# A change to a kernel

A Trainium2 kernel in raw Bass. Each change is traced through the code before it is run; then its result is given, and at the end why.

## The inputs

From the reference program:

~~~python
kernel_name = 'mk_flamingo_gated_d2_seqx_r4_8895c2'
~~~

The reference program's inputs, by name, type and shape:

~~~text
x: float32 [16, 128, 512]
ctx_2048: float32 [16, 128, 512]
g_xattn: float32 [2]
g_ffn: float32 [2]
L0_xattn_Wh: float32 [4, 128, 128]
L0_xattn_wg_w: float32 [512, 512]
L0_xattn_wo_w: float32 [512, 512]
L0_xattn_gn_gamma: float32 [512]
L0_xattn_gn_beta: float32 [512]
L0_ffn_gate_w: float32 [512, 8]
L0_ffn_w1: float32 [8, 512, 256]
L0_ffn_b1: float32 [8, 256]
L0_ffn_w2: float32 [8, 256, 512]
L0_ffn_b2: float32 [8, 512]
L0_ffn_shared_w1: float32 [512, 512]
L0_ffn_shared_b1: float32 [512]
L0_ffn_shared_w2: float32 [512, 512]
L0_ffn_shared_b2: float32 [512]
L1_xattn_ln_w: float32 [512]
L1_xattn_ln_b: float32 [512]
L1_xattn_wq: float32 [2048, 512]
L1_xattn_wq_scale: float32 []
L1_xattn_q_in_scale: float32 [512]
L1_xattn_wqx: float32 [2048, 512]
L1_xattn_wqx_scale: float32 []
L1_xattn_qx_in_scale: float32 [512]
L1_xattn_wk: float32 [1024, 512]
L1_xattn_wk_scale: float32 []
L1_xattn_k_in_scale: float32 [512]
L1_xattn_wv: float32 [1024, 512]
L1_xattn_wv_scale: float32 []
L1_xattn_v_in_scale: float32 [512]
L1_xattn_w_kv_x: float32 [2048, 512]
L1_xattn_qln_w: float32 [128]
L1_xattn_qln_b: float32 [128]
L1_xattn_kln_w: float32 [128]
L1_xattn_kln_b: float32 [128]
L1_xattn_qxln_w: float32 [128]
L1_xattn_qxln_b: float32 [128]
L1_xattn_kxln_w: float32 [128]
L1_xattn_kxln_b: float32 [128]
L1_xattn_wproj: float32 [512, 4096]
L1_xattn_proj_w_scale: float32 []
L1_xattn_proj_in_scale: float32 []
L1_xattn_proj_smooth: float32 [4096]
L1_ffn_W_up: float32 [512, 512]
L1_ffn_W_down: float32 [512, 512]
L1_ffn_W_gate: float32 [8, 512]
L1_ffn_W_expert: float32 [512, 512]
~~~

## The kernel

This version passes the check below. Parts that the changes do not touch are left out, as marked.

~~~python
import numpy as np
import concourse.bass as bass
from concourse import mybir
from contextlib import ExitStack, contextmanager
FP32 = mybir.dt.float32
F32R = mybir.dt.float32r
BF16 = mybir.dt.bfloat16
F16 = mybir.dt.float16
I16 = mybir.dt.int16
U32 = mybir.dt.uint32
ALU = mybir.AluOpType
ACT = mybir.ActivationFunctionType
AX = mybir.AxisListType
P = 128
B = 16
D = 512
KT = D // P
C = 4
J = B // C
# ... lines 20 to 26 left out
QH = 4
QG = 2
# ... lines 29 to 45 left out
def ramp(b):
    return bass.ds(b * P, P)
# ... lines 48 to 57 left out
def tile_statistics(nc, env, dve, stats, count, tiles, done=0):
# ... lines 59 to 63 left out
def three_products(nc, out, a_hi, a_lo, b_hi, b_lo, first, last):
    nc.tensor.matmul(out, a_hi, b_hi, start=first, stop=False)
    nc.tensor.matmul(out, a_hi, b_lo, start=False, stop=False)
    return nc.tensor.matmul(out, a_lo, b_hi, start=False, stop=last)
# ... lines 68 to 77 left out
        self.nc, self.env, self.rows, self.lo, self.hi, self.hs = nc, env, rows, lo, hi, hs
# ... lines 79 to 150 left out
    def at(self, i, delay):
        if not isinstance(i, int):
            return None
        n, rest = divmod(i - LATE_FIRST - delay, LATE_EVERY)
        return n if rest == 0 and 0 <= n < self.count else None
# ... lines 156 to 200 left out
class Retention:
# ... lines 202 to 205 left out
        self.nc, self.env = nc, env
        def at(name, kb, shape, dt=FP32):
            return mem.at("a_" + name, kb, shape, dt)
# ... lines 209 to 224 left out
        self.xn = [at(f"xn{i}", 112 + 8 * i, [P, J, D]) for i in range(2)]
        self.cT = [at(f"cT{i}", 128 + 8 * i, [P, J, KT, P]) for i in range(2)]
        self.pT = at("pT", 144, [P, KT, CW])
# ... lines 228 to 233 left out
    def sync(self, sp):
        env, dram = self.env, self.env.dram
# ... lines 236 to 249 left out
        for c in range(C):
            if c >= 2:
                sp.wait_ge(self.s_ps, c - 1)
# ... lines 253 to 258 left out
        nc, env = self.nc, self.env
# ... lines 260 to 266 left out
    def tensor(self, pe):
        nc, env = self.nc, self.env
        bank = env.bank
# ... lines 270 to 299 left out
        def scored(c):
# ... lines 301 to 308 left out
            last.then_inc(self.s_ps, 1)
# ... lines 310 to 325 left out
    def scalar(self, act):
        nc, env = self.nc, self.env
        bank = env.bank
# ... lines 329 to 337 left out
        nc.scalar.activation(env.gate_tanh[:], env.par[:, 0:4], ACT.Tanh).then_inc(self.tanh, 1)
# ... lines 339 to 346 left out
        for c in range(C):
            for h in range(KT):
                act.wait_ge(self.p_ps, c * KT + h + 1)
                if c:
                    act.wait_ge(self.s_ps, c)
                nc.scalar.activation(self.pT[:, h, :], bank[h][:], ACT.Copy).then_inc(self.p_sb, 1)
# ... lines 353 to 363 left out
    def vector(self, dve):
        nc, env = self.nc, self.env
        bank, v = env.bank, nc.vector
        def statistics(c):
            if c:
                dve.wait_ge(self.x_in[c], 16)
            else:
                for j in range(J):
                    dve.wait_ge(self.tile_in[j], 16)
                    v.bn_stats(env.st[:, j, :], env.x_res[:, j, :]).then_inc(self.stats, 1)
# ... lines 374 to 377 left out
        def normalise(c):
# ... lines 379 to 383 left out
            for j in range(J):
                t = c * J + j
                v.tensor_scalar(self.xn[c % 2][:, j, :], env.x_res[:, t, :], env.mv[:, t, 0:1], env.rstd[:, t:t + 1],
                                ALU.subtract, ALU.mult).then_inc(self.normed, 1)
# ... lines 388 to 394 left out
        def added(c):
            dve.wait_ge(self.s_ps, c + 1)
# ... lines 397 to 420 left out
        def half_constants():
# ... lines 422 to 438 left out
            v.tensor_tensor(env.k_w[:], env.col("head_wb", 2), env.sigma[:, 2:3], ALU.mult).then_inc(steps, 1)
# ... lines 440 to 446 left out
        v.tensor_tensor(self.m[1][:], bank[7][:].rearrange("p (h n) -> p h n", h=KT), self.m[0][:].bitcast(FP32),
                        ALU.subtract).then_inc(self.m_split, 1)
# ... lines 449 to 462 left out
        v.tensor_tensor(self.wo[1][:], self.wo_raw[:], self.wo[0][:].bitcast(FP32), ALU.subtract).then_inc(self.wo_lo, 1)
# ... lines 464 to 474 left out
class Values:
    A = ("u_ps", "u_sb", "o_ps", "o_in", "stat", "aggr", "eps_in", "root", "recip", "y_n", "t_ps", "y_T", "z_in", "hi_in",
         "lo_in", "out_ps", "x_in", "final")
    def __init__(self, nc, env, mem, sems, re, so):
        self.nc, self.env, self.re, self.so = nc, env, re, so
        def at(name, kb, shape, dt=FP32):
            return mem.at("v_" + name, kb, shape, dt)
        (self.u_ps, self.u_sb, self.o_ps, self.o_in, self.stat, self.aggr, self.eps_in, self.root, self.recip, self.y_n,
         self.t_ps, self.y_T, self.z_in, self.hi_in, self.lo_in, self.out_ps, self.x_in, self.final) = sems
# ... lines 484 to 488 left out
        self.st, self.mv = at("st", 157.25, [P, J, 6]), at("mv", 157.375, [P, J, 2])
# ... lines 490 to 514 left out
    def gpsimd(self, pool):
        so = self.so
        self.nc.gpsimd.memset(so.mhalf[:], -0.5).then_inc(so.ve_in, 1)
        pool.wait_ge(so.ve_in, 1)
# ... lines 519 to 525 left out
    def tensor(self, pe):
        nc, env, re, so = self.nc, self.env, self.re, self.so
        bank = env.bank
# ... lines 529 to 554 left out
        def turned(c):
            pe.wait_ge(self.y_n, c * J + J)
            for f in range(KT):
# ... lines 558 to 560 left out
                last.then_inc(self.t_ps, 1)
# ... lines 562 to 584 left out
    def scalar(self, act):
        nc, env = self.nc, self.env
        bank = env.bank
# ... lines 588 to 601 left out
        def turned(c):
            for f in range(KT):
                act.wait_ge(self.t_ps, c * KT + f + 1)
# ... lines 605 to 623 left out
    def vector(self, dve):
        nc, env, re, so = self.nc, self.env, self.re, self.so
        bank, v, st, mv = env.bank, nc.vector, self.st, self.mv
        def headed(c):
# ... lines 628 to 631 left out
            for j in range(J):
                v.bn_aggr(mv[:, j, :], st[:, j, :]).then_inc(self.aggr, 1)
            dve.wait_ge(self.aggr, c * J + J)
            v.tensor_scalar(self.va[:], mv[:, :, 1], GN_EPS, None, ALU.add).then_inc(self.eps_in, 1)
# ... lines 636 to 638 left out
            for j in range(J):
                if c:
                    dve.wait_ge(self.t_ps, c * KT)
                v.tensor_scalar(self.yn[:, j, :], self.o_sb[:, j, :], mv[:, j, 0:1], self.rs[:, j:j + 1],
                                ALU.subtract, ALU.mult).then_inc(self.y_n, 1)
        def turned(c):
# ... lines 645 to 651 left out
            for f in range(KT):
                dve.wait_ge(self.hi_in, c * KT + f + 1)
                v.tensor_tensor(self.z_lo[c % 2][:, f, :], self.z[:, f, :], self.z_hi[c % 2][:, f, :].bitcast(FP32),
                                ALU.subtract).then_inc(self.lo_in, 1)
        def projected(c):
            if c == 1:
                dve.wait_ge(self.y_n, C * J)
            if c == 2:
                dve.wait_ge(self.t_ps, C * KT)
                so.normalise(dve, 1, range(J))
            for j in range(J):
# ... lines 663 to 677 left out
                if c == 3 and j == 2:
                    dve.wait_ge(self.x_in, c * J + j + 1)
                    for t in range(c * J, c * J + J - 1):
                        v.bn_stats(env.st[:, t, :], env.x_res[:, t, :]).then_inc(self.final, 1)
# ... lines 682 to 712 left out
class Route:
# ... lines 714 to 719 left out
    def place(self, nc, ctx, mem):
        self.gT = mem.at("r_gT", 164, [P, CW], F32R)
        self.b2 = mem.at("r_b2", 166, [P, D], F32R)
        self.tok_in, self.word_in, self.b1_in, self.b2_in, self.gT_in = (
            ctx.enter_context(nc.semaphore("r_" + n)) for n in ("tok_in", "word_in", "b1_in", "b2_in", "gT_in"))
# ... lines 725 to 730 left out
class Sorting:
    N = SLOTS_N
    def __init__(self, nc, env, ctx, mem, xT, route, units):
        self.nc, self.env, self.xT, self.route, self.units = nc, env, xT, route, units
        at = [78.0]
        def sb(name, shape, dt=FP32):
            kb = at[0]
            at[0] += -(-int(np.prod(shape[1:])) // 8) * 32 / KB
            return mem.at("r_" + name, kb, shape, dt)
        self.xn = [mem.at(f"r_xn{c}", 88 + 8 * c, [P, J, D]) for c in range(C)]
# ... lines 741 to 767 left out
        (self.wg_in, self.wg_hi, self.wg_lo, self.normed, self.turned, self.hi_in, self.lo_in,
         self.lps, self.lsb, self.tps, self.lg_in, self.dif_in, self.e1_in, self.made, self.pad_in, self.scan_in, self.sort_ps,
         self.at_in, self.b2_raw_in, self.b2_hi_in, self.g_in, self.gtp, self.steps, self.gate_steps,
         self.ve_in, self.rs_in) = (
             ctx.enter_context(nc.semaphore("r_" + n)) for n in (
# ... lines 773 to 799 left out
    def row_factors(self, pool, c):
        nc, s = self.nc, slice(c * J, c * J + J)
        nc.gpsimd.tensor_scalar(self.ve[:], self.env.mv[:, s, 1], 1.0, LN_EPS, ALU.mult, ALU.add).then_inc(self.ve_in, 1)
        pool.wait_ge(self.ve_in, c + 2)
        nc.gpsimd.tensor_tensor(self.env.rstd[:, s], self.ve[:], self.mhalf[:], ALU.pow).then_inc(self.rs_in, 1)
# ... lines 805 to 816 left out
    def gate_low(self, pool):
        pool.wait_ge(self.wg_hi, 1)
        self.nc.gpsimd.tensor_tensor(self.wg[:, :, LOW:LOW + E], self.wg_raw[:, :, 0:E], self.wg[:, :, 0:E].bitcast(FP32),
                                     ALU.subtract).then_inc(self.wg_lo, 1)
    def normalise(self, dve, c, js):
        env = self.env
        dve.wait_ge(self.rs_in, c + 1)
        for j in js:
            t = c * J + j
            self.nc.vector.tensor_scalar(self.xn[c][:, j, :], env.x_res[:, t, :], env.mv[:, t, 0:1], env.rstd[:, t:t + 1],
                                         ALU.subtract, ALU.mult).then_inc(self.normed, 1)
# ... lines 828 to 839 left out
    def low(self, dve, c):
        for k in range(KT):
            dve.wait_ge(self.hi_in, c * KT + k + 1)
            self.nc.vector.tensor_tensor(self.xT[1][:, ck_lo(c, k)], self.env.bank[k][:],
                                         self.xT[0][:, ck(c, k)].bitcast(FP32), ALU.subtract).then_inc(self.lo_in, 1)
# ... lines 845 to 878 left out
        nc, env = self.nc, self.env
        bank, ident = env.bank, env.ident
# ... lines 881 to 915 left out
        nc, env = self.nc, self.env
# ... lines 917 to 921 left out
        nc, env = self.nc, self.env
# ... lines 923 to 937 left out
        nc, env = self.nc, self.env
        act.wait_ge(self.gtp, 1)
        nc.scalar.activation(self.route.gT[:], env.bank[7][:], ACT.Copy).then_inc(self.route.gT_in, 1)
    def vector(self, dve, sh):
        nc, env, route, N = self.nc, self.env, self.route, self.N
        v = nc.vector
        bank, cols, oh, eos = env.bank, self.cols, self.oh, self.eos
# ... lines 945 to 965 left out
        v.tensor_tensor(self.dif[:], self.top[:, :, 1], self.top[:, :, 0], ALU.subtract).then_inc(self.dif_in, 1)
# ... lines 967 to 996 left out
        v.tensor_tensor(self.begin[:], end, self.tiles[0][:, 4:], ALU.subtract).then_inc(steps, n_.one())
# ... lines 998 to 1048 left out
    def gates(self, dve):
        nc, env, route = self.nc, self.env, self.route
# ... lines 1051 to 1070 left out
        v.tensor_tensor(gpad[:, :, :, 2 * (E + 1):2 * (E + 1) + E], self.gsum[:].rearrange(spread, c=C), g_hi,
                        ALU.subtract).then_inc(self.g_in, 1)
        dve.wait_ge(self.b2_hi_in, 1)
        v.tensor_tensor(self.b2_lo[:], self.b2_raw[:], self.b2_hi[:].bitcast(FP32), ALU.subtract).then_inc(steps, n_.one())
# ... lines 1075 to 1090 left out
SLOTS = (80, 0, 16, 32, 48)
# ... lines 1092 to 1094 left out
    def at(self, name, kb, shape, dt=FP32):
        return self.nc.alloc_sbuf_tensor_at(name, shape, dt, offset=self.base + int(kb * KB))
class UnitWeights:
    def __init__(self, nc, env, ctx, mem):
        self.nc, self.env = nc, env
# ... lines 1100 to 1106 left out
        self.experts_in, self.raw_in0, self.raw_in1, self.hi_in, self.lo_in = (
            ctx.enter_context(nc.semaphore("u_" + n)) for n in ("experts_in", "raw_in0", "raw_in1", "hi_in", "lo_in"))
# ... lines 1109 to 1125 left out
class Routed:
# ... lines 1127 to 1129 left out
        self.nc, self.env, self.units, self.ready, self.route, self.so = nc, env, units, ready, route, sorting
# ... lines 1131 to 1184 left out
    def down(self, pe, s):
# ... lines 1186 to 1188 left out
        if s >= 2:
            pe.wait_ge(self.y_in, s - 1)
# ... lines 1191 to 1210 left out
    def scalar(self, act):
        nc, env = self.nc, self.env
# ... lines 1213 to 1228 left out
        def y_out(s):
# ... lines 1230 to 1232 left out
            nc.scalar.activation(self.y[s % 2][:], env.bank[6 + s % 2][:], ACT.Copy).then_inc(self.y_in, 1)
# ... lines 1234 to 1250 left out
        nc, env = self.nc, self.env
# ... lines 1252 to 1268 left out
    def sync(self, sp):
# ... lines 1270 to 1273 left out
        for s in range(SLOTS_N):
            sp.wait_ge(self.y_in, s + 1)
# ... lines 1276 to 1286 left out
class SharedAndQuantised:
    FS = 2 * HT
    def __init__(self, nc, env, ctx, mem, xT, units, hidden, ready, routed, n2, route, so):
        self.nc, self.env, self.xT, self.units, self.hid, self.ready, self.ro, self.route = (
            nc, env, xT, units, hidden, ready, routed, route)
# ... lines 1292 to 1294 left out
        self.xn = mem.at("z_xn", 136, [P, J, D])
# ... lines 1296 to 1301 left out
        (self.h_ps, self.h_in, self.lo_in, self.y_ps, self.x_in, self.stats, self.chain, self.n2_in, self.normed,
         self.turned, self.copied, self.y_in, self.clamped, self.whole, self.q_in, stored0, stored1) = (
             ctx.enter_context(nc.semaphore("z_" + n)) for n in (
# ... lines 1305 to 1325 left out
        nc, env = self.nc, self.env
        act.wait_ge(self.h_ps, self.FS)
        bank, bias = env.bank[self.FIRST_BANKS[f]], env.col("b1", 2 * E + f)
        nc.scalar.activation(self.h0[:, f, :], bank[:], ACT.Gelu, bias=bias)
        nc.scalar.activation(self.h0_hi[:, f, :], bank[:], ACT.Gelu, bias=bias).then_inc(self.h_in, 1)
    def first_low(self, dve, f):
        dve.wait_ge(self.h_in, f + 1)
        self.nc.vector.tensor_tensor(self.h0_lo[:, f, :], self.h0[:, f, :], self.h0_hi[:, f, :].bitcast(FP32),
                                     ALU.subtract).then_inc(self.lo_in, 1)
    def hidden(self, pe, c, fs):
        nc, env = self.nc, self.env
# ... lines 1337 to 1349 left out
        nc, env = self.nc, self.env
# ... lines 1351 to 1369 left out
    def turn(self, pe, c):
        nc, env = self.nc, self.env
        pe.wait_ge(self.normed, c * J + J)
        for k in range(KT):
            if c:
                pe.wait_ge(self.y_in, (c * KT - KT + k + 1) * 4)
            else:
                pe.wait_ge(self.ro.y_in, SLOTS_N)
# ... lines 1378 to 1393 left out
        nc, env = self.nc, self.env
# ... lines 1395 to 1401 left out
    def scaled(self, act, c, k, vs=range(4)):
        nc, env = self.nc, self.env
# ... lines 1404 to 1412 left out
        for v in vs:
            nc.scalar.activation(self.y[n % 2][:, v * CW:(v + 1) * CW], source, ACT.Identity,
                                 scale=env.qa[:, v * KT + k:v * KT + k + 1],
                                 bias=env.qb[:, v * KT + k:v * KT + k + 1]).then_inc(self.y_in, 1)
# ... lines 1417 to 1452 left out
        nc, env = self.nc, self.env
# ... lines 1454 to 1466 left out
    def low(self, dve, c, f):
# ... lines 1468 to 1470 left out
        nc.vector.tensor_tensor(self.hid.h_lo[u][:, i, :], self.hid.h[u][:, i, :],
                                self.hid.h_hi[u][:, i, :].bitcast(FP32), ALU.subtract).then_inc(self.lo_in, 1)
    def added(self, dve, c, j):
        nc, env = self.nc, self.env
# ... lines 1475 to 1477 left out
        nc.vector.scalar_tensor_tensor(env.x_res[:, t, :], env.bank[2 + j % 2][:], env.gate_tanh[:, 2:3],
                                       env.x_res[:, t, :], ALU.mult, ALU.add).then_inc(self.x_in, 1)
    def combine(self, dve, c, j):
        nc, env = self.nc, self.env
# ... lines 1482 to 1489 left out
    def statistics(self, dve, c, j):
        nc, env = self.nc, self.env
        t = c * J + j
        dve.wait_ge(self.x_in, t + 1)
        nc.vector.bn_stats(env.st[:, t, :], env.x_res[:, t, :]).then_inc(self.stats, 1)
        dve.wait_ge(self.stats, 2 * t + 1)
        nc.vector.bn_aggr(env.mv[:, t, :], env.st[:, t, :]).then_inc(self.stats, 1)
    def normalise(self, dve, c):
        nc, env = self.nc, self.env
# ... lines 1499 to 1501 left out
        for j in range(J):
            t = c * J + j
            nc.vector.tensor_scalar(self.xn[:, j, :], env.x_res[:, t, :], env.mv[:, t, 0:1], env.rstd[:, t:t + 1],
                                    ALU.subtract, ALU.mult).then_inc(self.normed, 1)
    def rounded(self, dve, c, k):
# ... lines 1507 to 1510 left out
        dve.wait_ge(self.y_in, n * 4 + 4)
# ... lines 1512 to 1571 left out
        nc, env = self.nc, self.env
# ... lines 1573 to 1580 left out
class Dense:
    STEPS = 7 + J
    def __init__(self, nc, env, ctx, mem, home, late, wp_in, a_ps, e_in, x_in, mhalf):
        self.nc, self.env, self.late = nc, env, late
        self.wp_in, self.a_ps, self.e_in, self.rows_in, self.mhalf = wp_in, a_ps, e_in, x_in, mhalf
        def at(name, kb, shape, dt=FP32):
            return mem.at("d_" + name, kb, shape, dt)
        kv, kvx, wq, wqx, spare = (SLOTS[h] for h in home)
        self.raw, self.w = {}, {}
        for name, hi, lo, n in (("gate1", 149, 147, P), ("up", spare, spare + 8, D), ("down", 139, 131, D),
                                ("expert", kv, kv + 8, D)):
            self.raw[name] = at("raw_" + name, lo, [P, KT, n])
            self.w[name] = [at(f"{name}_hi", hi, [P, KT, n], F32R), at(f"{name}_lo", lo, [P, KT, n], F32R)]
        self.hi, self.lo = ([at(f"xT_{n}{c}", kb + 8 * i, [P, KT, CW], F32R) for c, kb in enumerate((kvx, wq, wqx, 64))]
                            for i, n in enumerate(("hi", "lo")))
        self.xn = [at(f"xn{i}", kb, [P, J, D]) for i, kb in enumerate((151, 160))]
        self.h_hi, self.h_lo = (at("h_" + n, 96 + 8 * i, [P, KT, CW], F32R) for i, n in enumerate(("hi", "lo")))
        self.lgT = [at(f"lgT{i}", 168 + 2 * i, [P, CW]) for i in range(2)]
        self.lg, self.top = (at(n, kb, [P, B, 8]) for n, kb in (("lg", 159.5), ("top", 172)))
        self.dif, self.e1, self.s1, self.g0, self.g1, self.ve = (at(n, 159 + i / 16, [P, B]) for i, n in enumerate(
            ("dif", "e1", "s1", "g0", "g1", "ve")))
        (self.w_in, self.whi, self.wlo, self.stats, self.rstd_in, self.normed, self.turned, self.hi_in, self.lo_in,
         self.gate_ps, self.gate_out, self.gates, self.h_ps, self.hhi, self.hlo, self.rows_ps, self.added,
         self.out_in) = ctx.enter_context(cleared_semaphores(nc, ["d_" + n for n in (
             "w_in", "whi", "wlo", "stats", "rstd_in", "normed", "turned", "hi_in", "lo_in", "gate_ps", "gate_out", "gates",
             "h_ps", "hhi", "hlo", "rows_ps", "added", "out_in")]))
        self.n = {"up": 1, "down": 2, "gate1": 3, "expert": 4}
        self.bank = env.bank
# ... lines 1609 to 1620 left out
    def sync(self, sp):
# ... lines 1622 to 1624 left out
        for t in range(B):
            sp.wait_ge(self.added, self.shared_row(t))
            sp.dma_start(self.env.dram["out"][t], self.env.x_res[:, t, :]).then_inc(self.out_in, 16)
# ... lines 1628 to 1630 left out
        last = self.nc.scalar.activation(self.w[name][0][:, a:b, :], self.raw[name][:, a:b, :], ACT.Copy)
        if b == KT:
            last.then_inc(self.whi, 1)
    def low(self, dve, name, a, b):
# ... lines 1635 to 1637 left out
        if name == "gate1":
            self.nc.vector.tensor_tensor(hi[:, :, LOW:LOW + E], self.raw[name][:, :, 0:E], hi[:, :, 0:E].bitcast(FP32),
                                         ALU.subtract).then_inc(self.wlo, 1)
            return
        last = self.nc.vector.tensor_tensor(lo[:, a:b, :], self.raw[name][:, a:b, :], hi[:, a:b, :].bitcast(FP32),
                                            ALU.subtract)
        if b == KT:
            last.then_inc(self.wlo, 1)
    def statistics(self, dve, tiles):
        for t in tiles:
            dve.wait_ge(self.rows_in, 3 * B + t + 1)
            self.nc.vector.bn_stats(self.env.st[:, t, :], self.env.x_res[:, t, :]).then_inc(self.stats, 1)
    def aggregate(self, dve, c):
        dve.wait_ge(self.stats, c * 2 * J + J)
        for t in range(c * J, c * J + J):
            self.nc.vector.bn_aggr(self.env.mv[:, t, :], self.env.st[:, t, :]).then_inc(self.stats, 1)
    def rstd(self, pool, c):
        nc, env, s = self.nc, self.env, slice(c * J, c * J + J)
        pool.wait_ge(self.stats, c * 2 * J + 2 * J)
        nc.gpsimd.tensor_scalar(self.ve[:, s], env.mv[:, s, 1], 1.0, LN_EPS, ALU.mult, ALU.add).then_inc(self.rstd_in, 1)
        pool.wait_ge(self.rstd_in, 2 * c + 1)
        nc.gpsimd.tensor_tensor(env.rstd[:, s], self.ve[:, s], self.mhalf[:, 0:J], ALU.pow).then_inc(self.rstd_in, 1)
    def normalise(self, dve, c, js):
        env = self.env
        dve.wait_ge(self.rstd_in, 2 * c + 2)
        if c == 1:
            dve.wait_ge(self.a_ps, 2 * Q * B)
        if c >= 2:
            dve.wait_ge(self.turned, (c - 1) * KT)
        for j in js:
            t = c * J + j
            self.nc.vector.tensor_scalar(self.xn[c % 2][:, j, :], env.x_res[:, t, :], env.mv[:, t, 0:1],
                                         env.rstd[:, t:t + 1], ALU.subtract, ALU.mult).then_inc(self.normed, 1)
    def turn(self, pe, c, ks):
        pe.wait_ge(self.normed, c * J + J)
        for k in ks:
            if c * KT + k >= 2:
                pe.wait_ge(self.lo_in, c * KT + k - 1)
            if c == 3 and k == 1:
                pe.wait_ge(self.gates, 1)
            for j in range(J):
                last = self.nc.tensor.transpose(self.bank[2 + k % 2][:, ramp(j)], self.xn[c % 2][:, j, ramp(k)],
                                                self.env.ident[:])
            last.then_inc(self.turned, 1)
    def x_hi(self, act, c, ks):
        for k in ks:
            act.wait_ge(self.turned, c * KT + k + 1)
            self.nc.scalar.activation(self.hi[c][:, k, :], self.bank[2 + k % 2][:], ACT.Copy).then_inc(self.hi_in, 1)
    def x_lo(self, dve, c, ks):
        for k in ks:
            dve.wait_ge(self.hi_in, c * KT + k + 1)
            self.nc.vector.tensor_tensor(self.lo[c][:, k, :], self.bank[2 + k % 2][:], self.hi[c][:, k, :].bitcast(FP32),
                                         ALU.subtract).then_inc(self.lo_in, 1)
# ... lines 1691 to 1729 left out
    def turn_logits(self, pe, c):
# ... lines 1731 to 1733 left out
        for j in range(J):
            last = self.nc.tensor.matmul(self.bank[3][:, E * j:E * j + E], self.lgT[c % 2][:, ramp(j)], self.env.fold[:],
                                         start=True, stop=True)
        last.then_inc(self.gate_ps, 1)
    def best(self, dve, c):
# ... lines 1739 to 1746 left out
        v.tensor_tensor(self.dif[:, s], self.top[:, s, 1], self.top[:, s, 0], ALU.subtract).then_inc(self.gates, 1)
# ... lines 1748 to 1764 left out
    def up(self, pe, c, f):
        if c == 0 and f == 0:
            pe.wait_ge(self.wlo, self.n["up"])
            pe.wait_ge(self.lo_in, KT)
            pe.wait_ge(self.e_in, 3 * Q * B)
# ... lines 1770 to 1772 left out
        for k in range(KT):
            last = three_products(self.nc, self.bank[f % 2][:], w[0][:, k, ramp(f)], w[1][:, k, ramp(f)],
# ... lines 1775 to 1781 left out
    def h_low(self, dve, c, f):
        dve.wait_ge(self.hhi, c * KT + f + 1)
        self.nc.vector.scalar_tensor_tensor(self.h_lo[:, f, :], self.bank[f % 2][:], 0.0, self.h_hi[:, f, :].bitcast(FP32),
                                            ALU.max, ALU.subtract).then_inc(self.hlo, 1)
# ... lines 1786 to 1904 left out
def attention(nc, env, ctx, mem, ready, late, sh):
    n_ = "t_"
    def sb(name, kb, shape, dt=FP32):
        return mem.at(n_ + name, kb, shape, dt)
    NH = 2 * QH + 2 * QG
    KH = 2 * QH
    slots = [sb(f"slot{i}", kb, [P, 2, KT, D], F32R) for i, kb in enumerate(SLOTS)]
    halves16 = [sb(f"half{i}", kb, [P, 2, KT, D], F16) for i, kb in enumerate(SLOTS)]
    slots32 = [sb(f"raw{i}", kb, [P, 2, 4, D]) for i, kb in enumerate(SLOTS)]
    hn = sb("hn", 64, [P, NH, P])
    hT = sb("hT", 70, [P, NH, P])
    sc = sb("sc", 76, [P, KH, P])
# ... lines 1917 to 1924 stand in the diff
    c_hi = sb("c_hi", 164, [P, KT, P], F32R)
    c_lo = sb("c_lo", 166, [P, KT, P], F32R)
    cr0 = sb("cr0", 112, [P, KT, P])
    c0_hi = sb("c0_hi", 114, [P, KT, P], F32R)
    c0_lo = sb("c0_lo", 116, [P, KT, P], F32R)
# ... lines 1930 to 1941 stand in the diff
    b3 = [bank[i][:].rearrange("p (h n) -> p h n", n=P) for i in range(8)]
    M = Q * B
    FIRST, LOOPS = 3, 4
    KV, KVX, WQ_, WQX, SPARE = range(5)
    homes = [[1, 2, 4, 0, 3]]
    for _ in range(Q):
        kv, kvx, wq, wqx, spare = homes[-1]
        homes.append([spare, kv, kvx, wq, wqx])
    LAST_ROWS = (1, 3, 4, 5)
    ROW_PIECES = {1: range(0, 3), 2: range(3, 4), 3: range(4, 6), 4: range(6, 9), 5: range(9, 12), 6: range(12, 16)}
    de = Dense(nc, env, ctx, mem, homes[Q - 1], late, wp_in, a_ps, e_in, x_in, mhalf)
    def side(part):
        return slice((1 - part) * QH, (1 - part) * QH + QH)
# ... lines 1955 to 1968 left out
    def has(m):
        return not isinstance(m, int) or 0 <= m < M
    def later(m, first):
        return not isinstance(m, int) or m >= first
# ... lines 1973 to 2061 left out
    def gpsimd(pool):
        def context(m):
# ... lines 2064 to 2069 left out
            nc.gpsimd.tensor_tensor(c_lo[:], cr[:], c_hi[:].bitcast(FP32), ALU.subtract).then_inc(clo_in, 1)
        def rstd(m, part):
            lo, hi = ((KH, NH), (0, KH))[part]
            pool.wait_ge(red, m * 2 + part + 1)
            env.carry(pool)
            nc.gpsimd.tensor_scalar(ve[:, lo:hi], ss[:, lo:hi], 1.0 / P, LN_EPS, ALU.mult, ALU.add
                                    ).then_inc(ve_in, 1)
            pool.wait_ge(ve_in, m * 2 + part + 1)
            nc.gpsimd.tensor_tensor(rs[:, lo:hi], ve[:, lo:hi], mhalf[:, lo:hi], ALU.pow).then_inc(rs_in, 1)
        def step(i, par, quarter):
# ... lines 2080 to 2085 left out
            if has(i + 2):
                context(i + 2)
            if has(i + 1):
# ... lines 2089 to 2092 left out
        nc.gpsimd.tensor_tensor(c0_lo[:], cr0[:], c0_hi[:].bitcast(FP32), ALU.subtract).then_inc(clo_in, 1)
# ... lines 2094 to 2102 left out
    def tensor(pe):
# ... lines 2104 to 2111 left out
        def keys_values(m, par, quarter):
# ... lines 2113 to 2115 left out
            pe.wait_ge(xh_in[par], (m - par) * 8 + 16)
            if later(m, 1):
                pe.wait_ge(n_in, m * 4 - 3)
            else:
                pe.wait_ge(sh.x_in, C * J - 1)
            project(bank[2][:, 0:256], w, 256, 512, xh[par], 2)
            project(bank[2][:, 256:512], w, 0, 256, xh[par], 3).then_inc(a_ps, 1)
        def context_keys_values(m, quarter):
# ... lines 2124 to 2127 left out
            if later(m, 1):
                pe.wait_ge(n_in, m * 4 - 2)
            else:
                pe.wait_ge(sh.x_in, C * J)
            hi, lo = (c_hi, c_lo) if later(m, 1) else (c0_hi, c0_lo)
            for k in range(KT):
                last = three_products(nc, bank[3][:], hi[:, k, :], lo[:, k, :], w[0][:, k, :], w[1][:, k, :], k == 0,
                                      k == KT - 1)
            last.then_inc(a_ps, 1)
        def queries(m, par, quarter):
            if opens(m):
                pe.wait_ge(q_w, 16 * (m // B + 1))
            if later(m, 1):
                pe.wait_ge(e_in, m * 3 - 1)
            project(bank[0][:], halves(m, quarter, WQ_), 0, D, xh[par], 0).then_inc(b_ps, 1)
            if opens(m):
                pe.wait_ge(qx_w, 16 * (m // B + 1))
            if later(m, 1):
                pe.wait_ge(e_in, m * 3)
            project(bank[1][:], halves(m, quarter, WQX), 0, D, xh[par], 1).then_inc(b_ps, 1)
        def turn(m):
            if later(m, 1):
                pe.wait_ge(ex_in, m * 2 - 1)
            else:
                pe.wait_ge(sh.copied, KT)
            for part, (out, heads) in enumerate(((4, range(KH, NH)), (0, range(0, QH)), (1, range(QH, KH)))):
                pe.wait_ge(n_in, m * 4 + part + 2)
                for n, h in enumerate(heads):
                    last = nc.tensor.transpose(b3[out][:, n, :], hn[:, h, :], env.ident[:])
                last.then_inc(t_ps, 1)
        def scores(m):
            pe.wait_ge(e_in, m * 3 + 3)
            for part in range(2):
                if part and later(m, 1):
                    pe.wait_ge(ex_in, m * 2)
                if part and later(m, 3):
                    pe.wait_ge(x_in, m - 2)
                for h in range(QH):
                    last = nc.tensor.matmul(b3[4 + part][:, h, :], hT[:, (1 - part) * QH + h, :],
                                            hT[:, KH + (1 - part) * QG + h // 2, :], start=True, stop=True)
                last.then_inc(s_ps, 1)
        def turn_probs(m):
            for part in range(2):
                pe.wait_ge(pn_in, m * 2 + part + 1)
                if later(m, 1):
                    pe.wait_ge(y_in, m * 8 - 4 + 4 * part)
                for h in range(QH):
                    last = nc.tensor.transpose(b3[6 + part][:, h, :], sc[:, (1 - part) * QH + h, :], env.ident[:])
# ... lines 2176 to 2187 stand in the diff
                pe.wait_ge(wp_in, m // B * 2 + 2)
            pe.wait_ge(cq_in, m * 2 + 2)
            pe.wait_ge(ex_in, read)
            if later(m, 1):
                pe.wait_ge(x_in, m)
            for h in range(KH):
                last = nc.tensor.matmul(bank[5][:], cq[par][:, h, :], wp[:, h, :], start=h == 0, stop=h == KH - 1)
            last.then_inc(pj_ps, 1)
        def step(i, par, quarter):
            if has(i + 1):
                keys_values(i + 1, 1 - par, quarter)
                context_keys_values(i + 1, quarter)
            if has(i - 1):
                turn_probs(i - 1)
            if has(i - 3):
                output(i - 3, 1 - par, min(i, M) * 2 if isinstance(i, int) else i * 2, quarter)
            if has(i):
                turn(i)
            if has(i - 1):
                attend(i - 1, 1 - par)
            if has(i):
                scores(i)
            if has(i + 1):
                queries(i + 1, 1 - par, quarter)
        def last_steps():
            pe.wait_ge(n_in, M * 4 - 2)
# ... lines 2214 to 2240 left out
    def scalar(act):
# ... lines 2242 to 2259 left out
        def squares_a(m):
            if later(m, 1):
                act.wait_ge(red, m * 2 - 1)
            for part in range(2):
# ... lines 2264 to 2275 left out
                nc.scalar.activation(sqk[:, part * QG:part * QG + QG, :], b3[2 + part][:, 0:2, :], ACT.Square,
                                     scale=1.0 if part else env.sigma[:, 2:3]).then_inc(sqa_in, 1)
        def values(m, par):
            if later(m, 2):
                act.wait_ge(pv_ps, m * 2 - 2)
            for part in range(2):
                nc.scalar.activation(vv[par][:, part * QG:part * QG + QG, :], b3[2 + part][:, 2:4, :], ACT.Copy,
                                     scale=1.0 if part else env.sigma[:, 3:4]).then_inc(vcp_in, 1)
        def squares_b(m):
            for part in range(2):
                act.wait_ge(b_ps, m * 2 + part + 1)
                nc.scalar.activation(hn[:, part * QH:part * QH + QH, :], b3[part][:], ACT.Square,
                                     scale=env.sigma[:, part:part + 1]).then_inc(sqb_in, 1)
        def exps(m):
            if later(m, 1):
                act.wait_ge(pt_ps, m * 2)
            for part in range(2):
                act.wait_ge(mx_in, m * 2 + part + 1)
                for n in range(QH):
                    h = (1 - part) * QH + n
                    last = nc.scalar.activation(sc[:, h, :], b3[4 + part][:, n, :], ACT.Exp, bias=mx[:, h:h + 1],
                                                accum_out=sm[:, h:h + 1])
                last.then_inc(ex_in, 1)
        def probs_out(m):
            for part in range(2):
                act.wait_ge(pt_ps, m * 2 + part + 1)
                nc.scalar.activation(pT[:, side(part), :], b3[6 + part][:], ACT.Copy).then_inc(pt_in, 1)
        def heads_out(m):
# ... lines 2304 to 2312 left out
            act.wait_ge(t_ps, m * 3 + 1)
            nc.scalar.activation(hT[:, KH:KH + QG, :], b3[4][:, 0:2, :], ACT.Identity, scale=env.k_w[:],
                                 bias=env.col("head_wb", 3))
            nc.scalar.activation(hT[:, KH + QG:NH, :], b3[4][:, 2:4, :], ACT.Identity, scale=env.col("head_wb", 6),
                                 bias=env.col("head_wb", 7)).then_inc(e_in, 1)
            for part in range(2):
                act.wait_ge(t_ps, m * 3 + 2 + part)
                nc.scalar.activation(hT[:, part * QH:part * QH + QH, :], b3[part][:], ACT.Identity,
                                     scale=env.q_wb[:, 2 * part:2 * part + 1],
                                     bias=env.q_wb[:, 2 * part + 1:2 * part + 2]).then_inc(e_in, 1)
        def scaled_out(m, quarter):
            if later(m, 1):
                act.wait_ge(cq_in, m * 2)
            for part in range(2):
                act.wait_ge(pv_ps, m * 2 + part + 1)
                for h in range(QH):
                    n = quarter_of(m, quarter) * 8 + (1 - part) * QH + h
                    nc.scalar.activation(y[:, part, ramp(h)], b3[6 + part][:, h, :], ACT.Copy,
                                         scale=env.smooth8[:, n:n + 1]).then_inc(y_in, 1)
        def step(i, par, quarter):
            if has(i - 1):
                exps(i - 1)
            if has(i):
                squares_b(i)
            if has(i + 1):
                squares_a(i + 1)
            if has(i - 1):
                probs_out(i - 1)
            if has(i):
# ... lines 2342 to 2344 left out
            if has(i + 1):
                values(i + 1, 1 - par)
# ... lines 2347 to 2350 left out
            if has(i - 1):
# ... lines 2352 to 2381 left out
    def vector(dve):
        def sums_a(m):
            dve.wait_ge(sqa_in, m * 2 + 2)
            nc.vector.tensor_reduce(ss[:, KH:NH], sqk[:], op=ALU.add, axis=AX.X).then_inc(red, 1)
        def sums_b(m):
            dve.wait_ge(sqb_in, m * 2 + 2)
            nc.vector.tensor_reduce(ss[:, 0:KH], hn[:, 0:KH, :], op=ALU.add, axis=AX.X).then_inc(red, 1)
        def normalise(bk, lo, hi):
# ... lines 2390 to 2398 stand in the diff
            normalise(3, KH + QG, NH)
        def normalise_b(m):
            dve.wait_ge(rs_in, m * 2 + 2)
            normalise(0, 0, QH)
            normalise(1, QH, KH)
        def maxima(m):
            for part in range(2):
                dve.wait_ge(s_ps, m * 2 + part + 1)
                nc.vector.tensor_reduce(mx[:, side(part)], b3[4 + part][:], op=ALU.max, axis=AX.X, negate=True
                                        ).then_inc(mx_in, 1)
        def probabilities(m):
            for part in range(2):
                s = side(part)
                dve.wait_ge(ex_in, m * 2 + part + 1)
                nc.vector.reciprocal(ri[:, s], sm[:, s]).then_inc(sum_in, 1)
                dve.wait_ge(sum_in, m * 2 + part + 1)
                nc.vector.tensor_tensor(sc[:, s, :], sc[:, s, :], ri[:, s].unsqueeze(2).broadcast_to([P, QH, P]),
                                        ALU.mult).then_inc(pn_in, 1)
        def rounded(m, par, part):
            dve.wait_ge(y_in, m * 8 + 4 * part + 4)
            if later(m, 2):
                dve.wait_ge(pj_ps, m - 1)
            round_fp8(nc, dve, rnd, m * 4 + 2 * part, y[:, part, :],
                      cq[par][:, side(part), :].rearrange("p h n -> p (h n)")).then_inc(cq_in, 1)
        def residual(m, quarter):
            dve.wait_ge(pj_ps, m + 1)
            row = env.x_res[:, m % B if quarter is None else bass.ds(m - quarter * B, 1), :]
            product = bank[5][:] if quarter is None else bank[5][:].unsqueeze(1)
            nc.vector.scalar_tensor_tensor(row, product, env.coef[:, 1:2], row, ALU.mult, ALU.add).then_inc(x_in, 1)
        def step(i, par, quarter):
            opened, split = late.at(i, 0), late.at(i, 2)
            if has(i - 1):
# ... lines 2431 to 2437 left out
            if has(i) and later(i, 1):
                sums_b(i)
            if has(i - 2):
                rounded(i - 2, par, 0)
            if number(i) == M - 3:
                de.normalise(dve, 0, range(2))
            if number(i) == M - 2:
                de.normalise(dve, 0, range(2, J))
            if opened is not None:
                late.means(dve, opened)
                late.centre_heads(dve, opened, 0)
            if split is not None:
# ... lines 2450 to 2455 stand in the diff
                sh.rounded(dve, C - 2, KT - 1)
            if has(i - 2):
                rounded(i - 2, par, 1)
            if has(i - 3):
                residual(i - 3, quarter)
            if opened is not None:
                late.centre_heads(dve, opened, 1)
            if split is not None:
# ... lines 2464 to 2469 stand in the diff
        def last_steps():
            maxima(M - 2)
            de.normalise(dve, 1, range(J))
            probabilities(M - 2)
            sums_b(M - 1)
            de.x_lo(dve, 0, range(2))
# ... lines 2476 to 2481 stand in the diff
            maxima(M - 1)
            de.statistics(dve, (10, 11))
            de.aggregate(dve, 2)
            probabilities(M - 1)
            de.h_low(dve, 0, 0)
# ... lines 2487 to 2492 stand in the diff
            de.normalise(dve, 2, range(J))
            rounded(M - 1, 1 - M % 2, 0)
            de.h_low(dve, 0, 2)
            rounded(M - 1, 1 - M % 2, 1)
            residual(M - 2, None)
            de.low(dve, "expert", 0, KT)
            de.h_low(dve, 0, 3)
            de.x_lo(dve, 2, range(2))
            residual(M - 1, None)
            de.x_lo(dve, 2, range(2, KT))
            de.statistics(dve, (14, 15))
# ... lines 2504 to 2509 stand in the diff
        steps(dve, step)
        last_steps()
        de.vector(dve)
    return sync, gpsimd, tensor, scalar, vector
def sorted_to_attention(nc, env, xT, units, mem, hs, n2, route, so):
# ... lines 2515 to 2562 left out
def build(nc, dram):
    env = Env()
    env.dram = dram
    with ExitStack() as top:
        def sb(ctx, name, shape, dt=FP32):
            return ctx.enter_context(nc.sbuf_tensor(name, shape, dt))
        env.bank = [top.enter_context(nc.psum_tensor(f"bank{i}", [P, D], FP32)) for i in range(8)]
        env.x_res = top.enter_context(nc.sbuf_tensor("x_res", [P, B, D], FP32, side="right"))
# ... lines 2571 to 2575 left out
        env.par = sb(top, "par", [P, NPAR])
        env.ident = sb(top, "ident", [P, P])
        env.fold = sb(top, "fold", [P, E])
        env.gate_tanh = sb(top, "gate_tanh", [P, 4])
        env.st = sb(top, "st", [P, B, 6])
        env.mv = sb(top, "mv", [P, B, 2])
        env.rstd = sb(top, "rstd", [P, B])
        env.moe = sb(top, "moe", [P, B])
        env.col = lambda name, i: env.par[:, COLS[name][0] + i:COLS[name][0] + i + 1]
        env.cols = lambda name: env.par[:, COLS[name][0]:COLS[name][1]]
# ... lines 2586 to 2589 left out
        env.carry = carry
        env.qa = sb(top, "qa", [P, 4 * KT])
        env.qb = sb(top, "qb", [P, 4 * KT])
        env.wfac = sb(top, "wfac", [P, 4 * KT])
        env.smooth8 = sb(top, "smooth8", [P, Q * 8])
        env.coef = sb(top, "coef", [P, 2])
        env.q_wb = sb(top, "q_wb", [P, 4])
        env.k_w = sb(top, "k_w", [P, 1])
        env.sigma = sb(top, "sigma", [P, 4])
# ... lines 2599 to 2609 left out
def laid_out(i):
# ... lines 2611 to 2643 left out
    wq, wqx, wk, wv, wkv, wp = (i["L1_xattn_" + n] for n in ("wq", "wqx", "wk", "wv", "w_kv_x", "wproj"))
# ... lines 2645 to 2682 left out
~~~

## The check

Each version is built for the chip and then run in the instruction-level simulator with its race detector on. The run must end, and the outputs must be finite and agree with the reference within bounds. A version can fail by a data race, a semaphore race, a deadlock, NaN or inf, wrong values, a read of memory that it has not written, or a refusal by the build. The simulator fills memory that was never written with NaN and refuses most reads of bytes that still belong to an earlier tile. The race detector takes semaphore waits and drains, with what follows from them, as order. Queue order serves between TensorE's matmuls and transposes, except in the row-tile case below; on another engine it does not order a compute instruction's write after an earlier compute instruction's read, whatever the distance. It also counts as data races, when nothing orders them, two engines on one PSUM bank and 32-partition quadrant, reads included; two matmuls from different row tiles of one tiling mode into one bank and quadrant; and two Pool instructions in which different Q7 cores both read or both write the same 16 partitions, the cores being counted from each operand's start partition. A wait on an engine's compute instruction covers its earlier compute instructions. Most reads of SBUF or PSUM bytes last written under another tensor's name are refused, padding included.

## Change 1, to the kernel above

~~~diff
--- before.py
+++ after.py
@@ -1917,8 +1917,10 @@
     xh = [sb("xh0", 168, [P, KT, 4, P], F16), sb("xh1", 96, [P, KT, 4, P], F16)]
     cr = sb("cr", 104, [P, KT, P])
     sqk = sb("sqk", 106, [P, 2 * QG, P])
-    pT = sb("pT", 108, [P, KH, P])
-    vv = [sb(f"vv{i}", 112 + 2 * i, [P, 2 * QG, P]) for i in range(2)]
+    pT = sb("pT", 108, [P, KH, P], F32R)
+    pT_lo = sb("pT_lo", 100, [P, KH, P], F32R)
+    vv = [sb(f"vv{i}", 112 + 2 * i, [P, 2 * QG, P], F32R) for i in range(2)]
+    vv_lo = [sb(f"vv_lo{i}", 160 + 2 * i, [P, 2 * QG, P], F32R) for i in range(2)]
     y = sb("y", 116, [P, 2, QH * P], BF16)
     cq = [sb(f"cq{i}", 118 + 2 * i, [P, KH, P], F16) for i in range(2)]
     wp = sb("wp", 122, [P, 8, D], F16)
@@ -1930,12 +1932,12 @@
     ss, ve, mhalf, rs = (sb(n, 130 + i / 16, [P, NH]) for i, n in enumerate(("ss", "ve", "mhalf", "rs")))
     mx, sm, ri = (sb(n, 130.25 + i / 32, [P, KH]) for i, n in enumerate(("mx", "sm", "ri")))
     (cr_in, xh_in0, xh_in1, chi_in, clo_in, a_ps, b_ps, sqa_in, vcp_in, sqb_in,
-     red, ve_in, rs_in, n_in, t_ps, e_in, s_ps, mx_in, ex_in, sum_in, pn_in, pt_ps, pt_in, pv_ps, y_in,
+     red, ve_in, rs_in, n_in, t_ps, e_in, s_ps, mx_in, ex_in, sum_in, pn_in, pt_ps, pt_in, ptl_in, pv_ps, y_in,
      rnd, cq_in, pj_ps, x_in, half_in, wp_in, wraw_in, kv_w, kvx_w, q_w, qx_w) = (
          ctx.enter_context(cleared_semaphores(nc, [n_ + n for n in (
              "cr_in", "xh_in0", "xh_in1", "chi_in", "clo_in", "a_ps",
              "b_ps", "sqa_in", "vcp_in", "sqb_in", "red", "ve_in", "rs_in", "n_in", "t_ps", "e_in", "s_ps",
-             "mx_in", "ex_in", "sum_in", "pn_in", "pt_ps", "pt_in", "pv_ps", "y_in", "rnd", "cq_in",
+             "mx_in", "ex_in", "sum_in", "pn_in", "pt_ps", "pt_in", "ptl_in", "pv_ps", "y_in", "rnd", "cq_in",
              "pj_ps", "x_in", "half_in", "wp_in", "wraw_in", "kv_w", "kvx_w", "q_w", "qx_w")])))
     xh_in = (xh_in0, xh_in1)
     bank = env.bank
@@ -2176,12 +2178,11 @@
                 last.then_inc(pt_ps, 1)
         def attend(m, par):
             for part in range(2):
-                pe.wait_ge(pt_in, m * 2 + part + 1)
+                pe.wait_ge(ptl_in, m * 2 + part + 1)
                 for g in range(QG):
-                    h = (1 - part) * QH + 2 * g
-                    last = nc.tensor.matmul(bank[6 + part][:, g * 256:(g + 1) * 256],
-                                            vv[par][:, (1 - part) * QG + g, :], pT[:, h:h + 2, :],
-                                            start=True, stop=True)
+                    h, v = (1 - part) * QH + 2 * g, (1 - part) * QG + g
+                    last = three_products(nc, bank[6 + part][:, g * 256:(g + 1) * 256], vv[par][:, v, :],
+                                          vv_lo[par][:, v, :], pT[:, h:h + 2, :], pT_lo[:, h:h + 2, :], True, True)
                 last.then_inc(pv_ps, 1)
         def output(m, par, read, quarter):
             if opens(m):
@@ -2390,9 +2391,23 @@
             nc.vector.tensor_tensor(hn[:, lo:hi, :], b3[bk][:, 0:hi - lo, :],
                                     rs[:, lo:hi].unsqueeze(2).broadcast_to([P, hi - lo, P]),
                                     ALU.mult).then_inc(n_in, 1)
+        def values_low(m, par):
+            dve.wait_ge(vcp_in, m * 2 + 2)
+            if later(m, 2):
+                dve.wait_ge(pv_ps, m * 2 - 2)
+            nc.vector.scalar_tensor_tensor(vv_lo[par][:, 0:QG, :], b3[2][:, 2:4, :], env.sigma[:, 3:4],
+                                           vv[par][:, 0:QG, :].bitcast(FP32), ALU.mult, ALU.subtract)
+            nc.vector.tensor_tensor(vv_lo[par][:, QG:2 * QG, :], b3[3][:, 2:4, :],
+                                    vv[par][:, QG:2 * QG, :].bitcast(FP32), ALU.subtract)
+        def probs_low(m):
+            for part in range(2):
+                dve.wait_ge(pt_in, m * 2 + part + 1)
+                if part == 0 and later(m, 1):
+                    dve.wait_ge(pv_ps, m * 2)
+                nc.vector.tensor_tensor(pT_lo[:, side(part), :], b3[6 + part][:], pT[:, side(part), :].bitcast(FP32),
+                                        ALU.subtract).then_inc(ptl_in, 1)
         def normalise_a(m):
             dve.wait_ge(rs_in, m * 2 + 1)
-            dve.wait_ge(vcp_in, m * 2 + 2)
             if later(m, 1):
                 dve.wait_ge(t_ps, m * 3 - 2)
             normalise(2, KH, KH + QG)
@@ -2450,6 +2465,8 @@
                 late.lo_segs(dve, split, late.SEGS[2:4])
             if has(i):
                 normalise_b(i)
+            if has(i - 1):
+                probs_low(i - 1)
             if has(i + 1):
                 sums_a(i + 1)
             if not later(i, 1):
@@ -2464,6 +2481,7 @@
                 late.lo_plain(dve, split)
             de.after_residual(dve, number(i) - M)
             if has(i + 1):
+                values_low(i + 1, 1 - par)
                 normalise_a(i + 1)
             if number(i) - 1 in LAST_ROWS:
                 sh.rounded(dve, C - 1, LAST_ROWS.index(i - 1))
@@ -2476,6 +2494,7 @@
             rounded(M - 3, 1 - M % 2, 0)
             normalise_b(M - 1)
             de.x_lo(dve, 0, range(2, KT))
+            probs_low(M - 2)
             rounded(M - 3, 1 - M % 2, 1)
             residual(M - 4, None)
             de.x_lo(dve, 1, range(2))
@@ -2487,6 +2506,7 @@
             de.x_lo(dve, 1, range(2, KT))
             rounded(M - 2, M % 2, 0)
             de.h_low(dve, 0, 1)
+            probs_low(M - 1)
             rounded(M - 2, M % 2, 1)
             residual(M - 3, None)
             de.statistics(dve, (12, 13))
@@ -2504,6 +2524,7 @@
             de.aggregate(dve, 3)
         sh.normalise(dve, C - 1)
         sums_a(0)
+        values_low(0, 0)
         normalise_a(0)
         sums_b(0)
         sh.copy_last(dve)
~~~

### Trace

1. Hunks in order.
 - Tiles: `pT` and `vv` become F32R. `pT_lo` is new at 100 KB, [P, 8, 128]. `vv_lo0/1` are new at 160 and 162 KB, [P, 4, 128] each.
 - Semaphores: `ptl_in` is added to the tuple and to the name list.
 - `attend`: it waits on `ptl_in` and runs three products per group into banks 6 and 7.
 - Vector helpers: `values_low` reads banks 2/3 and `vv` and writes `vv_lo`. `probs_low` reads banks 6/7 and `pT` and writes `pT_lo`. `normalise_a` loses its `vcp_in` wait.
 - Vector step: `probs_low(i - 1)` follows `normalise_b(i)`, and `values_low(i + 1, 1 - par)` precedes `normalise_a(i + 1)`.
 - `last_steps`: `probs_low(M - 2)` and `probs_low(M - 1)` are placed.
 - Prologue: `values_low(0, 0)` is placed before `normalise_a(0)`.

2. Names. The new name sits between `pt_in` and `pv_ps` in both the tuple and the list, so the unpacking stays aligned.

3. Operands. ScalarE writes `vv` and `pT` as F32R, a 4-byte type in SBUF. Each `_lo` instruction has one PSUM tensor and one SBUF tensor, and `env.sigma[:, 3:4]` is a pointer scalar. The Trainium skill's PSUM page allows VectorE at most one tensor input from PSUM and says that pointer scalars do not count, so both forms are legal. The moving operand [P, 2, 128] gives 256 columns, inside one bank. Group g=1 opens with `start=True` in the same bank only after group g=0 has finished, so no partial sum is lost.

4. Does `vv_lo` hold the right residue? `vv` part 0 is bank 2 scaled by `sigma[:, 3:4]`, and `values_low` computes bank 2 times that sigma minus `vv`. Part 1 has scale 1.0 and is a plain subtraction. `probs_low` pairs `side(part)` with bank 6+part exactly as `probs_out` does. The arithmetic is consistent.

5. Banks 2/3. `values_low(m)` waits for `vcp_in` 2m+2, so both ScalarE copies are over. The next PE write, `keys_values(m+1)`, waits for `n_in` 4(m+1)-3 = 4m+1, which `normalise(2, ...)` of m raises after `values_low(m)` in the Vector queue. Bank 3 waits for 4m+2. The dropped wait is thus met just before `normalise_a` at both printed call sites.

6. Banks 6/7. For m=0, `probs_low` waits for `pt_in` 1, then 2. `attend(0)` overwrites bank 6 after `ptl_in` 1 and bank 7 after 2. For m=10 the waits are 21 and 22, and the same pairing holds. No two engines meet on a bank here.

7. Reuse of `pT_lo`. At m=10, `pv_ps` 20 means that attend(9) has finished both parts. At m=0 nothing precedes. `pT` is rewritten by `probs_out(m+1)` after `pt_ps`, which PE raises after `attend(m)`, which itself waited for `ptl_in`; the Vector reads of `pT` are covered.

8. Reuse of `vv_lo` in the loop. `values_low(10)` writes slot 0 after `pv_ps` 18, when attend(8), the last reader of that slot, is over. ScalarE's `values(12)` waits for `pv_ps` 22, after attend(10), which follows `probs_low(10)` and so follows `values_low(10)` as well.

9. Can the steady step deadlock? At i=10 the Vector queue runs `normalise_b(10)` and then `probs_low(9)`. PE `turn(10)` needs `n_in` 44, raised before `probs_low(9)`; `attend(9)` comes after it. ScalarE reaches `probs_out(9)` after `squares_a(11)`, which needs `red` 21, raised by `sums_a(10)` one step before, and keys for 11, gated by `normalise_a(10)` one step before. No cycle shows.

10. Space inside attention. `xh1` is 96 to 100 and `pT_lo` 100 to 104, with `cr` from 104. `vv_lo` is 160 to 164, with `c_hi` from 164 and `c_lo` 166 to 168. Slot 0 is 80 to 96. No overlap among these. The earlier phases' use of 100 to 104 and 160 to 164 is largely in left-out lines.

11. Space against Dense, which takes the same `mem` and is alive during the last steps. `self.xn` comes from `enumerate((151, 160))` with shape [P, J, D], 4 x 512 x 4 = 8 KiB. So `xn1` covers 160 to 168 KB: `j=0` is 160 to 162, exactly `vv_lo0`, and `j=1` is 162 to 164, exactly `vv_lo1`. Is `xn1` written while `vv_lo` is still needed?

12. The writer is `de.normalise(dve, 1, range(J))`, second in `last_steps`, with c % 2 = 1. Its waits are `rstd_in` 4 and `a_ps` 2*Q*B = 2M. The latter frees `c_hi` and `c_lo` at 164 to 168, the old tenants, and says nothing of attention to the values. `values_low(M-2)` ran in step M-3 and `values_low(M-1)` in step M-2, both before this instruction.

13. The readers. M = Q*B with B = 16 is even, so `attend(M-2)` reads `vv_lo[0]`. It waits for `ptl_in` 2(M-2)+1, raised by `probs_low(M-2)`. In the Vector queue that call comes after `de.normalise(dve, 1, ...)`, `probabilities(M-2)`, `sums_b(M-1)` and `normalise_b(M-1)`. The wait on it covers the earlier Vector instructions, so on every schedule `xn1` is already in 160 to 164 when PE takes `vv_lo[0]` as the stationary operand of the third product. The bytes were last written under `d_xn1`, while the read is under `t_vv_lo0`. `attend(M-1)` then meets the same with `vv_lo[1]`.

14. Would this count as a race first? The `xn1` write follows `maxima(M-2)`, whose `s_ps` wait covers PE through `scores(M-2)`, which lies after `attend(M-3)` in PE's step. Earlier reads of `vv_lo` are therefore ordered before the write, and the later read is ordered after it through `ptl_in`. The order is complete but wrong, so the detector has no pair here.

15. Remaining place: `h_hi` covers 96 to 104, so f=2 and f=3 share bytes with `pT_lo`. ScalarE's writes and PE's last steps are left out, so whether they precede `attend(M-1)` is not shown. Likewise `probs_low(M-1)` sits behind `h_low(dve, 0, 1)`; whether PE issues `up(0, 1)` before `attend(M-1)` is unseen. Either trouble would come after the `attend(M-2)` read.

16. Weighing: the overlap of `xn1` with `vv_lo` is certain on every schedule and is met at `attend(M-2)`. This stale-name read is refused before any wrong value reaches an output. Possible faults in unseen lines, a race or a deadlock near the tail, rank below it. The forecast is a refused read of another tile's bytes.

Verdict before the run: it reads memory that it has not written, or goes out of bounds (chance of passing: 3 in 100).

### Result

The version failed with a data race.

~~~text
RaceCondition: Single-core race (core 0)
WRITE(d_xn1_2161) without proper synchronization with prior op WRITE(t_vv_lo1_2123) which is DVE instruction #2185, but this WRITE is only synchronized with DVE instructions through #2181.
Prior Instruction I-20854 : DVE TensorScalarPtr wait:S[t_pv_ps]>=124 out=[dt.float32r@t_vv_lo1_2123_set:[[512, 128], [1, 256]]] in=[dt.float32@bank2_set+256:[[512, 128], [1, 256]], dt.float32@sigma_set+3:[[4, 128], [1, 1]], dt.float32@t_vv1_2121_set:[[512, 128], [1, 256]]] op0=AluOpType.mult reverse0=False op1=AluOpType.subtract reverse1=False apply_transpose=False is_tensor_scalar_addr=False is_scalar_tensor_tensor=True is_tensor_tensor_scan=False negate_second_output=False 
Current Instruction I-20867 : DVE TensorScalarPtr out=[dt.float32@d_xn1_2161_set+512:[[2048, 128], [1, 512]]] in=[dt.float32@x_res_set+2560:[[8192, 128], [1, 512]], dt.float32@mv_set+10:[[32, 128], [1, 1]], dt.float32@rstd_set+5:[[16, 128], [1, 1]]] op0=AluOpType.subtract reverse0=False op1=AluOpType.mult reverse1=False apply_transpose=False is_tensor_scalar_addr=False is_scalar_tensor_tensor=False is_tensor_tensor_scan=False negate_second_output=False  update:S[d_normed]++1
~~~

## Trying a fix

Step 11 holds the overlap: `d_xn1` tile 5 (+512) lands on `t_vv_lo1` at 162 KB. The prior write is `values_low(M - 1)`, DVE #2185 with `pv_ps` 124; `de.normalise(dve, 1, ...)` is ordered only through #2181. A repair must keep these bytes apart until `attend(M - 1)` ends.

~~~diff
--- before.py
+++ after.py
@@ -1594,7 +1594,7 @@
         self.hi, self.lo = ([at(f"xT_{n}{c}", kb + 8 * i, [P, KT, CW], F32R) for c, kb in enumerate((kvx, wq, wqx, 64))]
                             for i, n in enumerate(("hi", "lo")))
-        self.xn = [at(f"xn{i}", kb, [P, J, D]) for i, kb in enumerate((151, 160))]
+        self.xn = [at(f"xn{i}", kb, [P, J, D]) for i, kb in enumerate((151, 164))]
         self.h_hi, self.h_lo = (at("h_" + n, 96 + 8 * i, [P, KT, CW], F32R) for i, n in enumerate(("hi", "lo")))
-        self.lgT = [at(f"lgT{i}", 168 + 2 * i, [P, CW]) for i in range(2)]
+        self.lgT = [at(f"lgT{i}", 160 + 2 * i, [P, CW]) for i in range(2)]
         self.lg, self.top = (at(n, kb, [P, B, 8]) for n, kb in (("lg", 159.5), ("top", 172)))
         self.dif, self.e1, self.s1, self.g0, self.g1, self.ve = (at(n, 159 + i / 16, [P, B]) for i, n in enumerate(
~~~

`xn1` now covers 164 to 172: `c_hi`, `c_lo` and `xh0`, whose last readers precede `a_ps` 2M in PE's queue, so its present wait suffices. The displaced `lgT` takes 160 to 164, and `top` stays at 172. The risk is a left-out write of `lgT` before `attend(M - 1)` has read `vv_lo1`. The banks busy with attention, turning and `up` make that unlikely, though a tail deadlock or race may still show. Chance of passing: 72 in 100.

The patched version passed the check.

The pass confirms that `xn1` at 164 KB and `lgT` at 160 KB fit the waits already there; the patched version was not run on a chip. The patch cures the fault: the early write leaves the bytes of `vv_lo`, and no overlap or part of the change is given up. That `lgT` is written late enough was a guess at left-out lines. Neither of the two changed lines was tested alone.

## Why change 1 failed

The check's rule decides: outside TensorE only waits and drains, with what follows from them, give order, even between two writes of one engine. Neither `values_low` instruction has a `then_inc`.

Before the `xn1` write, `maxima(62)` waits for `s_ps` 126. Through `scores(62)` that reaches `n_in` 252 from `normalise_b(62)`, `ptl_in` 124 and `x_in` 60 from `residual(59)`, all raised before `values_low(63)`. `a_ps` 128 and `rstd_in` 4 add nothing later by the printed lines.

Before the change, the printed attention tiles left 160 to 164 KB free, and `a_ps` 128 protected `c_hi` and `c_lo` above it.

A chip would be harmed: `probs_low(62)` follows the `xn1` writes, and `attend(62)` waits on it, so PE would multiply by normalised rows instead of `vv_lo[0]` (not run). The write-write pair alone matters less, since the Trainium skill's PSUM page calls VectorE's queue strict FIFO.

The trace in hindsight. Steps 11 to 13 hold: they found the right overlap, though the stale reads by `attend(62)` and `attend(63)` were not run. Step 14 went wrong. It says "The order is complete but wrong, so the detector has no pair here", having compared the `xn1` write only with PE's reads. It did not pair that write with the Vector engine's own earlier write, `values_low(M-1)`, which step 12 had just placed before it in the same queue.

The first later Vector increments that could cover `values_low(63)` are those of `normalise_a(63)`. By the printed lines no wait in the Vector queue before `de.normalise(dve, 1, ...)` leads back to their `n_in` values 253 and 254. Tracing `s_ps` 126 back would have shown this. The race is also met earlier than the refused read that the trace forecast.

The sharing of `h_hi` with `pT_lo`, raised in step 15, remains in the patched version and passes.

To carry over. When a new buffer shares bytes with a later phase's tile, pair the later write with every earlier access, including writes by the same engine. For an earlier write without an increment, find, before the later write, a drain or a wait that reaches a later compute instruction of its engine. Such order alone is not enough: the later write must also come after the last read of the buffer.
